# A change to a kernel

A Trainium2 kernel in Tile for eight cores. Each change is traced through the code before it is run; then its result is given, and at the end why.

## The inputs

From the reference program:

~~~python
kernel_name = 'mk_adaln_d1_jaxref_r4_de4731'
~~~

The reference program's inputs, by name, type and shape, before any split over the cores:

~~~text
L0_attn_x: bfloat16 [4, 1024, 512]
L0_attn_qn_g: bfloat16 [512]
L0_attn_qn_b: bfloat16 [512]
L0_attn_kvn_g: bfloat16 [512]
L0_attn_kvn_b: bfloat16 [512]
L0_attn_Wq: bfloat16 [512, 512]
L0_attn_bq: bfloat16 [512]
L0_attn_Wkv: bfloat16 [512, 1024]
L0_attn_bkv: bfloat16 [1024]
L0_attn_Wo: bfloat16 [512, 512]
L0_attn_bo: bfloat16 [512]
L0_attn_ln_g: bfloat16 [32]
L0_attn_ln_b: bfloat16 [32]
L0_ffn_w_gate: bfloat16 [2048, 512]
L0_ffn_w_up: bfloat16 [2048, 512]
L0_ffn_w_down: bfloat16 [512, 2048]
L0_c: bfloat16 [4, 512]
L0_wmod: bfloat16 [512, 3072]
~~~

## The kernel

This version passes the check below.

~~~python
from contextlib import ExitStack
import numpy as np
import ml_dtypes
import concourse.bass as bass
from concourse import mybir
from concourse.libnrt import (
    TRN2_NUM_CORES_PER_NODE,
    PhysicalAddress,
    get_dma_mask_from_physical,
    logical_to_physical_core_id,
)
from concourse.kernels.custom_comms.operand import DstId, remote_transfer
BF = mybir.dt.bfloat16
F32 = mybir.dt.float32
I32 = mybir.dt.int32
ALU = mybir.AluOpType
AF = mybir.ActivationFunctionType
ET = mybir.EngineType
ALL = [list(range(8))]
NODE = TRN2_NUM_CORES_PER_NODE
SHIFT = 36.0
GOOD = 8 * 8192 - 0.5
SCALE = 32.0 ** -0.5
def input_shard_spec():
    b = ("core_a", "core_b")
    e = ("core_a", "core_b", "hbm")
    return {
        "L0_attn_x": (b, None, None),
        "L0_ffn_w_gate": (e, None),
        "L0_ffn_w_up": (e, None),
        "L0_ffn_w_down": (None, e),
    }
def _tables():
    bf = ml_dtypes.bfloat16
    f = np.float32
    ident = np.eye(128, dtype=f)
    blk = np.kron(np.eye(4, dtype=f), np.ones((32, 32), f))
    cen = ident - blk / 32.0
    rot = np.zeros((128, 128), f)
    for i in range(64):
        rot[2 * i, 2 * i + 1] = -1.0
        rot[2 * i + 1, 2 * i] = 1.0
    cr = cen @ rot
    sel = np.kron(np.eye(4, dtype=f), np.ones((32, 1), f))
    selb = np.zeros((128, 512), f)
    for h in range(64):
        selb[h, 32 * (h % 16):32 * (h % 16) + 32] = 1.0
    consts = np.concatenate([ident, cen.T, cr.T, sel, selb], axis=1).astype(bf)
    freq = (np.arange(0, 32, 2, dtype=f) / f(32)) * np.log(f(30000.0)).astype(f)
    trig, mask = [], []
    for p in range(2):
        pos = (2 * np.arange(512) + p).astype(f)
        ang = (pos[:, None] * freq[None, :]).astype(f).astype(np.float64)
        ang = np.tile(np.repeat(ang, 2, axis=1), (1, 4)).T
        k = np.arange(128)[:, None]
        q = np.arange(128)[None, :]
        own = (k <= q).astype(f)
        oth = (k <= q).astype(f) if p == 1 else (k < q).astype(f)
        trig.append(np.concatenate([np.cos(ang), np.sin(ang)], axis=1))
        mask.append(np.concatenate([own, oth], axis=1))
    core = np.zeros((8, 4, 132), f)
    for r in range(8):
        core[r, r // 2, 0:128] = 1.0
        core[r, :, 128] = 0.25 if r in (0, 1, 6, 7) else 0.0
        core[r, :, 129] = 1.0 if r in (4, 5) else 0.0
    return consts, np.concatenate(trig, axis=0).astype(f), np.concatenate(mask, axis=0).astype(bf), core.reshape(32, 132)
def _phys(arm, rank):
    me = arm.logical
    return logical_to_physical_core_id(me - me % 8 + rank, arm.node_id_4, trn_type="TRN2")
def _send(cc, arm, rank, sem, src, dst):
    pd = _phys(arm, rank)
    mask = get_dma_mask_from_physical(arm.pa.phys, pd)
    pa = PhysicalAddress.from_phys(pd)
    cc.remote_dma_fused([remote_transfer(
        dst_ids=[DstId(rid=pa.rid, pnc=pa.pnc)], dma_engine_mask=mask,
        remote_sem=sem.sem, src=src, dst=dst)])
def _nmask(arm, src_rank, dst_rank):
    return bin(get_dma_mask_from_physical(_phys(arm, src_rank), _phys(arm, dst_rank))).count("1")
def kernel(tc, ins, outs):
    nc = tc.nc
    I = {k[3:]: v[:] for k, v in ins.items()}
    PE, V, S, G, SY = nc.tensor, nc.vector, nc.scalar, nc.gpsimd, nc.sync
    consts_np, trig_np, mask_np, core_np = _tables()
    d_const = nc.inline_tensor(consts_np, name="tab_const")
    d_trig = nc.inline_tensor(trig_np, name="tab_trig")
    d_mask = nc.inline_tensor(mask_np, name="tab_mask")
    d_core = nc.inline_tensor(core_np, name="tab_core")
    pid = nc.sync.partition_id()
    par = pid % 2
    PSUM = bass.MemoryType.PSUM
    with ExitStack() as es:
        pool = es.enter_context(tc.sbuf_pool(name="sb", bufs=1))
        wk = es.enter_context(tc.sbuf_pool(name="wk", bufs=2))
        psa = es.enter_context(tc.tile_pool(name="psa", bufs=3, space=PSUM))
        psv = es.enter_context(tc.tile_pool(name="psv", bufs=1, space=PSUM))
        pss = es.enter_context(tc.tile_pool(name="pss", bufs=2, space=PSUM))
        def sb(name, shape, dt=BF):
            return pool.tile(shape, dt, name=name)
        def pA(shape=(128, 512), dt=F32):
            return psa.tile(list(shape), dt, name="pa", tag="pa")
        def pS(shape=(128, 2, 512), dt=F32):
            return pss.tile(list(shape), dt, name="ps", tag="ps")
        x_sb = sb("x_sb", [128, 4, 512])
        rows = sb("rows", [40, 128])
        cst = sb("cst", [128, 900])
        trig = sb("trig", [128, 2, 512], F32)
        mtab = sb("mtab", [128, 2, 128])
        wm = sb("wm", [128, 4, 1024])
        wms = sb("wms", [128, 4, 256])
        core = sb("core", [4, 132], F32)
        wq = sb("wq", [128, 4, 512])
        wkk = sb("wkk", [128, 4, 512])
        wv = sb("wv", [128, 4, 512])
        wo = sb("wo", [128, 4, 512])
        wgu = sb("wgu", [128, 2, 2, 512])
        wg, wu = wgu[:, 0], wgu[:, 1]
        wd = sb("wd", [128, 4, 256])
        brow = sb("brow", [1, 1024])
        mine = sb("mine", [128, 3072])
        ev = [sb(f"ev{i}", [128, 8, 1024]) for i in range(3)]
        KV = 4 * 256 + 2 * 528
        kv = [sb(f"kv{f}", [128, KV]) for f in range(2)]
        kvr = [sb(f"kvr{f}", [128, KV]) for f in range(2)]
        fl_s = sb("fl_s", [1, 16], F32)
        fl_r = sb("fl_r", [1, 8, 16], F32)
        mm_s = sb("mm_s", [4, 2, 256])
        mm_r = sb("mm_r", [4, 8, 2, 256])
        ys = nc.dram_tensor("ys_gather", [4, 4, 128, 2, 512], BF, kind="Internal")
        ys2 = nc.dram_tensor("ys_again", [4, 4, 128, 2, 512], BF, kind="Internal")
        cc = es.enter_context(tc.collective(
            replica_groups=ALL, shared_outs=[*[e[:] for e in ev], *[k[:] for k in kvr], mm_r[:], fl_r[:], ys[:], ys2[:]], sems=12))
        with tc.manual_schedule(engines={ET.PE, ET.Activation, ET.DVE, ET.SP}):
            def v4(ap):
                return ap.rearrange("(k p) -> k p", p=128)
            G.dma_start(out=rows[0:16, :], in_=I["c"].rearrange("b (k p) -> (b k) p", p=128))
            SY.dma_start(out=cst[:], in_=d_const[:, :])
            wmv = I["wmod"].rearrange("(k p) n -> p k n", p=128)
            SY.dma_start(out=wm[:, :, 512:1024], in_=wmv[:, :, 512:1024])
            SY.dma_start(out=core[:], in_=d_core[bass.ds(pid * 4, 4), :])
            SY.dma_start(out=x_sb[:], in_=I["attn_x"][0].rearrange("(j p two) d -> p j (two d)", j=4, two=2)[:, :, bass.ds(par * 512, 512)])
            SY.dma_start(out=wm[:, :, 0:512], in_=wmv[:, :, 0:512])
            wkvv = I["attn_Wkv"].rearrange("(k p) n -> p k n", p=128)
            for i, n in enumerate(["attn_qn_g", "attn_qn_b", "attn_kvn_g", "attn_kvn_b", "attn_bq"]):
                G.dma_start(out=rows[16 + 4 * i:20 + 4 * i, :], in_=v4(I[n]))
            G.dma_start(out=rows[36:40, :], in_=v4(I["attn_bkv"][0:512]))
            lnrow = sb("lnrow", [2, 128])
            for i, n in enumerate(["attn_ln_g", "attn_ln_b"]):
                G.dma_start(out=lnrow[i:i + 1, :].rearrange("o (a d) -> o a d", a=4), in_=I[n].unsqueeze(0).unsqueeze(0).to_broadcast([1, 4, 32]))
            SY.dma_start(out=wg, in_=I["ffn_w_gate"].rearrange("(h p) d -> p h d", p=128))
            SY.dma_start(out=wu, in_=I["ffn_w_up"].rearrange("(h p) d -> p h d", p=128))
            SY.dma_start(out=wkk[:], in_=wkvv[:, :, 0:512])
            SY.dma_start(out=wd[:], in_=I["ffn_w_down"].rearrange("(k p) n -> p k n", p=128))
            SY.dma_start(out=wq[:], in_=I["attn_Wq"].rearrange("(k p) n -> p k n", p=128))
            SY.dma_start(out=trig[:], in_=d_trig[bass.ds(par * 128, 128), :].rearrange("p (c t) -> p c t", c=2))
            SY.dma_start(out=wv[:], in_=wkvv[:, :, 512:1024])
            SY.dma_start(out=wms[:], in_=wmv[:, :, bass.ds(pid * 256 + 1024, 256)])
            SY.dma_start(out=mtab[:], in_=d_mask[bass.ds(par * 128, 128), :].rearrange("p (c t) -> p c t", c=2))
            G.dma_start(out=brow[:, 0:512], in_=I["attn_bkv"][512:1024].unsqueeze(0))
            G.dma_start(out=brow[:, 512:1024], in_=I["attn_bo"].unsqueeze(0))
            SY.dma_start(out=wo[:], in_=I["attn_Wo"].rearrange("(k p) n -> p k n", p=128))
            ident = cst[:, 0:128]
            cenT = cst[:, 128:256]
            crT = cst[:, 256:384]
            sel = cst[:, 384:388]
            selb = cst[0:64, 388:900]
            ones_r = sb("ones_r", [1, 128])
            V.memset(ones_r[:], 1.0)
            for f in range(2):
                V.memset(kv[f][:, 1024:KV].rearrange("p (j h e) -> p j h e", j=2, h=16)[:, :, :, 32:33], 1.0)
            st1 = sb("st1", [128, 4, 2], F32)
            st2 = sb("st2", [128, 4, 2], F32)
            h_sb = sb("h_sb", [128, 4, 512])
            hnT = sb("hnT", [128, 4, 512])
            ca1 = sb("ca1", [128, 512])
            sa = sb("sa", [128, 512])
            c16 = sb("c16", [128, 16], F32)
            s_hi = sb("s_hi", [128, 4, 4])
            s_lo = sb("s_lo", [128, 4, 4])
            sbb = sb("sbb", [128, 4, 128])
            onehot = sb("onehot", [4, 128])
            nshift = sb("nshift", [128, 1], F32)
            V.memset(nshift[:], -SHIFT)
            ones_c = sb("ones_c", [128, 1], F32)
            V.memset(ones_c[:], 1.0)
            ones_cb = sb("ones_cb", [128, 1])
            V.memset(ones_cb[:], 1.0)
            V.memset(fl_s[:], 0.0)
            def stats(j, src, st):
                bs = wk.tile([128, 6], F32, name="bs")
                V.bn_stats(out=bs[:], in_=src[:, j, :])
                V.bn_aggr(out=st[:, j, :], in_=bs[:])
            def rsq_steps(v, y, t, it=2):
                V.tensor_scalar(out=t[:].bitcast(I32), in0=v.bitcast(I32), scalar1=1, scalar2=None, op0=ALU.logical_shift_right)
                yield
                V.tensor_scalar(out=y[:].bitcast(I32), in0=t[:].bitcast(I32), scalar1=-1.0, scalar2=float(0x5F3759DF), op0=ALU.mult, op1=ALU.add)
                yield
                for _ in range(it):
                    V.tensor_tensor(out=t[:], in0=y[:], in1=y[:], op=ALU.mult)
                    yield
                    V.scalar_tensor_tensor(out=t[:], in0=t[:], scalar=-0.5, in1=v, op0=ALU.mult, op1=ALU.mult)
                    yield
                    V.scalar_tensor_tensor(out=y[:], in0=t[:], scalar=1.5, in1=y[:], op0=ALU.add, op1=ALU.mult)
                    yield
            def run(*gens):
                gens = list(gens)
                while gens:
                    for g in list(gens):
                        try:
                            next(g)
                        except StopIteration:
                            gens.remove(g)
            def chain(*gens):
                for g in gens:
                    yield from g
            def rstd4(st, nm):
                v = wk.tile([128, 4], F32, name="rsv")
                y, t = sb("rs_y" + nm, [128, 4], F32), sb("rs_t" + nm, [128, 4], F32)
                V.tensor_scalar(out=v[:], in0=st[:, :, 1], scalar1=1e-5, scalar2=0.0, op0=ALU.add, op1=ALU.add)
                return y, rsq_steps(v[:], y, t)
            pc = pA((128, 16), BF)
            PE.transpose(pc[:], rows[0:16, :], ident[0:16, 0:16])
            pob = pA((128, 4), F32)
            ohc = sb("ohc", [128, 4], F32)
            V.tensor_copy(out=c16[:], in_=pc[:])
            th = sb("th", [128, 16], F32)
            S.activation(out=th[:], in_=c16[:], func=AF.Tanh, scale=0.5)
            V.tensor_copy(out=onehot[:], in_=core[:, 0:128])
            PE.matmul(pob[:], lhsT=onehot[:], rhs=ident[0:4, 0:4], start=True, stop=True)
            sl = sb("sl", [128, 16], F32)
            sown = sb("sown", [128, 4, 4], F32)
            sown1 = sb("sown1", [128, 4], F32)
            shv = s_hi[:].rearrange("p k b -> p b k")
            V.scalar_tensor_tensor(out=sl[:], in0=th[:], scalar=1.0, in1=c16[:], op0=ALU.add, op1=ALU.mult)
            V.tensor_copy(out=ohc[:], in_=pob[:])
            V.tensor_scalar(out=shv, in0=sl[:].rearrange("p (b k) -> p b k", b=4), scalar1=0.5, scalar2=0.0, op0=ALU.mult, op1=ALU.add)
            stats(0, x_sb, st1)
            V.tensor_tensor(out=sown[:], in0=s_hi[:], in1=ohc[:].unsqueeze(1).to_broadcast([128, 4, 4]), op=ALU.mult)
            V.reduce_sum(out=sown1[:], in_=sown[:], axis=mybir.AxisListType.X)
            V.tensor_copy(out=sbb[:], in_=sown1[:].unsqueeze(2).to_broadcast([128, 4, 128]))
            for j in range(1, 4):
                stats(j, x_sb, st1)
            r1, g1 = rstd4(st1, "a")
            run(g1)
            V.scalar_tensor_tensor(out=s_lo[:].rearrange("p k b -> p b k"), in0=sl[:].rearrange("p (b k) -> p b k", b=4), scalar=0.5, in1=shv, op0=ALU.mult, op1=ALU.subtract)
            for m, dst in ((1, ca1), (0, sa)):
                p = pA()
                for k in range(4):
                    PE.matmul(p[:], lhsT=sbb[:, k, :], rhs=wm[:, k, 512 * m:512 * m + 512], start=k == 0, stop=k == 3)
                if m == 1:
                    S.add(out=dst[:], in_=p[:], add=1.0)
                else:
                    S.copy(out=dst[:], in_=p[:])
            for j in (3, 0, 1, 2):
                V.tensor_scalar(out=h_sb[:, j], in0=x_sb[:, j], scalar1=st1[:, j, 0:1], scalar2=r1[:, j:j + 1], op0=ALU.subtract, op1=ALU.mult)
            G.tensor_tensor(out=h_sb[:, 3], in0=h_sb[:, 3], in1=ca1[:], op=ALU.mult)
            G.tensor_tensor(out=h_sb[:, 3], in0=h_sb[:, 3], in1=sa[:], op=ALU.add)
            colt = sb("colt", [128, 26], F32)
            pc = pA((128, 48), BF)
            PE.transpose(pc[:, 0:40], rows[0:40, :], ident[0:40, 0:40])
            PE.transpose(pc[:, 40:42], lnrow[:], ident[0:2, 0:2])
            V.tensor_copy(out=colt[:], in_=pc[:, 16:42])
            qg, qb, kg, kb = (colt[:, 4 * i:4 * i + 4] for i in range(4))
            lng, lnb = colt[:, 24:25], colt[:, 25:26]
            qkb = sb("qkb", [128, 2, 4])
            V.tensor_copy(out=qkb[:, 0], in_=qb)
            V.tensor_copy(out=qkb[:, 1], in_=kb)
            for h in range(2):
                pt = pA((128, 1024), BF)
                for n, w in enumerate((wg, wu)):
                    for k in range(4):
                        PE.transpose(pt[:, n * 512 + k * 128:n * 512 + k * 128 + 128], w[:, h, 128 * k:128 * k + 128], ident)
                S.copy(out=mine[:, 1024 * h:1024 * h + 1024], in_=pt[:])
            for j in range(4):
                if j < 3:
                    V.tensor_tensor(out=h_sb[:, j], in0=h_sb[:, j], in1=ca1[:], op=ALU.mult)
                    V.tensor_tensor(out=h_sb[:, j], in0=h_sb[:, j], in1=sa[:], op=ALU.add)
                stats(j, h_sb, st2)
            waits = []
            pt = pA((128, 1024), BF)
            for h in range(2):
                for k in range(4):
                    PE.transpose(pt[:, h * 512 + k * 128:h * 512 + k * 128 + 128], wd[:, k, 128 * h:128 * h + 128], ident)
            S.mul(out=mine[:, 2048:3072], in_=pt[:], mul=0.5)
            for i in range(3):
                n = cc.remote_dma_broadcast_einops(ev[i][:], mine[:, 1024 * i:1024 * i + 1024], remote_sem=cc.sems[7 + i], repeat="R p f -> S p R f")
                waits.append((cc.sems[7 + i], n, ev[i][:]))
            pb = pA((128, 8), F32)
            bqk = sb("bqk", [128, 8], F32)
            for g in range(4):
                for k in range(4):
                    PE.matmul(pb[:, 4 + g:5 + g], lhsT=wkk[:, k, 128 * g:128 * g + 128], rhs=qkb[:, 1, k:k + 1], start=k == 0, stop=k == 3)
            for k in range(4):
                G.tensor_scalar(out=wkk[:, k], in0=wkk[:, k], scalar1=kg[:, k:k + 1], scalar2=0.0, op0=ALU.mult, op1=ALU.add)
            for g in range(4):
                for k in range(4):
                    PE.matmul(pb[:, g:g + 1], lhsT=wq[:, k, 128 * g:128 * g + 128], rhs=qkb[:, 0, k:k + 1], start=k == 0, stop=k == 3)
            for k in range(4):
                G.tensor_scalar(out=wq[:, k], in0=wq[:, k], scalar1=qg[:, k:k + 1], scalar2=0.0, op0=ALU.mult, op1=ALU.add)
            bv2 = sb("bv2", [1, 512])
            def v_prep():
                pv = pA((1, 512), F32)
                for k in range(4):
                    PE.matmul(pv[:], lhsT=qkb[:, 1, k:k + 1], rhs=wv[:, k, :], start=k == 0, stop=False)
                PE.matmul(pv[:], lhsT=ones_r[:, 0:1], rhs=brow[:, 0:512], start=False, stop=True)
                S.copy(out=bv2[:], in_=pv[:])
                for k in range(4):
                    G.tensor_scalar(out=wv[:, k], in0=wv[:, k], scalar1=kg[:, k:k + 1], scalar2=0.0, op0=ALU.mult, op1=ALU.add)
            v_prep()
            if True:
                pm = pA((4, 256), F32)
                for i in range(8):
                    PE.matmul(pm[:], lhsT=(s_hi if i < 4 else s_lo)[:, i % 4, :], rhs=wms[:, i % 4, :], start=i == 0, stop=i == 7)
                m0 = wk.tile([4, 256], F32, name="xh")
                m1 = wk.tile([4, 256], F32, name="xh")
                m2 = wk.tile([4, 256], F32, name="m2", bufs=1)
                S.copy(out=m0[:], in_=pm[:])
            r2, g2_ = rstd4(st2, "b")
            run(g2_)
            for j in range(4):
                hn = wk.tile([128, 512], BF, name="hn")
                V.tensor_scalar(out=hn[:], in0=h_sb[:, j], scalar1=st2[:, j, 0:1], scalar2=r2[:, j:j + 1], op0=ALU.subtract, op1=ALU.mult)
                pt = pA((128, 4, 128), BF)
                for k in range(4):
                    PE.transpose(pt[:, k, :], hn[:, 128 * k:128 * k + 128], ident)
                S.copy(out=hnT[:, :, 128 * j:128 * j + 128], in_=pt[:])
            V.tensor_tensor(out=bqk[:], in0=pb[:], in1=colt[:, 16:24], op=ALU.add)
            ep = sb("ep", [128, 4], F32)
            V.tensor_tensor(out=ep[:], in0=st2[:, :, 0], in1=st2[:, :, 0], op=ALU.mult)
            V.tensor_tensor(out=ep[:], in0=ep[:], in1=st2[:, :, 1], op=ALU.add)
            V.tensor_scalar(out=ep[:], in0=ep[:], scalar1=1e-20, scalar2=512.0 * SCALE / 1e-5, op0=ALU.max, op1=ALU.mult)
            V.reciprocal(out=ep[:], in_=ep[:])
            def mod_dve():
                V.tensor_scalar(out=m1[:], in0=m0[:], scalar1=0.0, scalar2=2.0, op0=ALU.is_ge, op1=ALU.mult)
                V.scalar_tensor_tensor(out=m2[:], in0=m0[:], scalar=-1.0, in1=m0[:], op0=ALU.mult, op1=ALU.max)
                V.tensor_scalar(out=m2[:], in0=m2[:], scalar1=core[:, 128:129], scalar2=0.0, op0=ALU.max, op1=ALU.add)
                V.tensor_scalar(out=m1[:], in0=m1[:], scalar1=-1.0, scalar2=0.0, op0=ALU.add, op1=ALU.add)
                V.tensor_tensor(out=m0[:], in0=m1[:], in1=m2[:], op=ALU.mult)
                V.tensor_scalar(out=m0[:], in0=m0[:], scalar1=core[:, 129:130], scalar2=0.0, op0=ALU.add, op1=ALU.add)
                V.tensor_copy(out=mm_s[:, 0], in_=m0[:])
                V.tensor_tensor(out=mm_s[:, 1], in0=m0[:], in1=mm_s[:, 0], op=ALU.subtract)
                n0 = cc.remote_dma_broadcast_einops(mm_r[:].rearrange("p r c n -> p r (c n)"), mm_s[:].rearrange("p c n -> p (c n)"), remote_sem=cc.sems[0], repeat="R p f -> S p R f")
                waits.append((cc.sems[0], n0, mm_r[:]))
                yield
            run(mod_dve())
            qT = sb("qT", [128, 4, 512])
            kTv = [kv[f][:, 0:1024].rearrange("p (g t) -> p g t", g=4) for f in range(2)]
            vAv = [kv[f][:, 1024:KV].rearrange("p (j h e) -> p j h e", j=2, h=16) for f in range(2)]
            kTr = [kvr[f][:, 0:1024].rearrange("p (g t) -> p g t", g=4) for f in range(2)]
            vAr = [kvr[f][:, 1024:KV].rearrange("p (j h e) -> p j h e", j=2, h=16) for f in range(2)]
            Q = {}
            def proj(w, f):
                wt, off = (wkk, 4) if w == "k" else (wq, 0)
                t0 = 256 * f
                t1 = wk.tile([128, 4, 256], BF, name="t1")
                t2 = wk.tile([128, 4, 256], BF, name="t2")
                tr = [trig[:, c, t0:t0 + 256].unsqueeze(1).to_broadcast([128, 2, 256]) for c in range(2)]
                for gp in range(2):
                    pa = pA((128, 2, 256))
                    A = wk.tile([128, 2, 256], F32, name="Aqk", bufs=3)
                    for g in (2 * gp, 2 * gp + 1):
                        for k in range(4):
                            PE.matmul(pa[:, g % 2], lhsT=wt[:, k, 128 * g:128 * g + 128], rhs=hnT[:, k, t0:t0 + 256], start=k == 0, stop=k == 3)
                    for g in (2 * gp, 2 * gp + 1):
                        S.activation(out=A[:, g % 2], in_=pa[:, g % 2], func=AF.Identity, bias=bqk[:, off + g:off + g + 1])
                    G.tensor_tensor(out=t2[:, 2 * gp:2 * gp + 2], in0=A[:], in1=tr[1], op=ALU.mult)
                    V.tensor_tensor(out=t1[:, 2 * gp:2 * gp + 2], in0=A[:], in1=tr[0], op=ALU.mult)
                Q[w, f] = (t1, t2)
                yield
            def rot(w, f):
                t1, t2 = Q[w, f]
                pr = pS((128, 4, 256))
                if f == 0:
                    rc = wk.tile([128, 4, 256], F32, name="rc" + w, bufs=1)
                elif w == "k":
                    rc = wgu[:].rearrange("p a b d -> p (a b d)").bitcast(F32).rearrange("p (g t) -> p g t", g=4)
                else:
                    rc = wkk[:].rearrange("p a d -> p (a d)").bitcast(F32).rearrange("p (g t) -> p g t", g=4)
                sq = wk.tile([128, 4, 256], BF, name="sq" + w, bufs=1)
                for gp in range(2):
                    PE.matmul(pr[:, 2 * gp:2 * gp + 2], lhsT=cenT, rhs=t1[:, 2 * gp:2 * gp + 2], start=True, stop=False)
                    PE.matmul(pr[:, 2 * gp:2 * gp + 2], lhsT=crT, rhs=t2[:, 2 * gp:2 * gp + 2], start=False, stop=True)
                S.activation(out=sq[:], in_=pr[:], func=AF.Square)
                S.copy(out=rc[:], in_=pr[:])
                Q[w, f] = (rc, sq)
                yield
            def var(f):
                pq = pA((128, 2, 2, 16))
                vv = wk.tile([128, 2, 2, 16], F32, name="vv", bufs=1)
                for i, w in enumerate("kq"):
                    rc, sq = Q[w, f]
                    for j in range(2):
                        for g in range(4):
                            PE.matmul(pq[:, j, i, 4 * g:4 * g + 4], lhsT=sq[:, g, 128 * j:128 * j + 128], rhs=sel, start=True, stop=True)
                V.scalar_tensor_tensor(out=vv[:].rearrange("p j w h -> p j (w h)"), in0=pq[:].rearrange("p j w h -> p j (w h)"), scalar=1.0 / 32.0,
                                       in1=ep[:, 2 * f:2 * f + 2].unsqueeze(2).to_broadcast([128, 2, 32]), op0=ALU.mult, op1=ALU.add)
                y = wk.tile([128, 2, 2, 16], F32, name="rs_yqk", bufs=1)
                t = wk.tile([128, 2, 2, 16], F32, name="rs_tqk", bufs=1)
                yield from (rsq_steps(vv[:].rearrange("p j w h -> p (j w h)"), y[:].rearrange("p j w h -> p (j w h)"), t[:].rearrange("p j w h -> p (j w h)")))
                rr = wk.tile([128, 2, 2, 2, 16], BF, name="rr", bufs=1)
                V.tensor_copy(out=rr[:, :, :, 0, :], in_=y[:])
                V.tensor_tensor(out=rr[:, :, :, 1, :], in0=y[:], in1=rr[:, :, :, 0, :], op=ALU.subtract)
                Q["rr", f] = rr
                yield
            def bct(f):
                rr = Q["rr", f]
                prr = pA((64, 2, 128), BF)
                for j in range(2):
                    PE.transpose(prr[:, j, :], rr[:, j].rearrange("p w c h -> p (w c h)"), ident)
                rrT = wk.tile([64, 256], BF, name="rrT", bufs=1)
                V.tensor_copy(out=rrT[:], in_=prr[:].rearrange("h j t -> h (j t)"))
                Q["rrT", f] = rrT
                yield
            def scale(w, f):
                rrT, rc = Q["rrT", f], Q[w, f][0]
                o = 0 if w == "k" else 32
                t0 = 256 * f
                for gp in range(2):
                    pg = pA((128, 2, 256))
                    for g2 in range(2):
                        g = 2 * gp + g2
                        PE.matmul(pg[:, g2], lhsT=selb[o:o + 32, 128 * g:128 * g + 128], rhs=rrT[o:o + 32, :], start=True, stop=True, tile_position=(o, 0))
                    if w == "k":
                        V.scalar_tensor_tensor(out=kTv[f][:, 2 * gp:2 * gp + 2, :], in0=pg[:], scalar=lng, in1=rc[:, 2 * gp:2 * gp + 2], op0=ALU.mult, op1=ALU.mult)
                    else:
                        q_ = wk.tile([128, 2, 256], F32, name="Aqk", bufs=3)
                        V.scalar_tensor_tensor(out=q_[:], in0=pg[:], scalar=lng, in1=rc[:, 2 * gp:2 * gp + 2], op0=ALU.mult, op1=ALU.mult)
                        V.tensor_scalar(out=qT[:, 2 * gp:2 * gp + 2, t0:t0 + 256], in0=q_[:], scalar1=lnb, scalar2=0.0, op0=ALU.add, op1=ALU.add)
                    yield
            def v_gen(f):
                for j in range(2):
                    pa = pA()
                    for k in range(4):
                        PE.matmul(pa[:], lhsT=hnT[:, k, 256 * f + 128 * j:256 * f + 128 * j + 128], rhs=wv[:, k, :], start=k == 0, stop=False)
                    PE.matmul(pa[:], lhsT=ones_r[:], rhs=bv2[:], start=False, stop=True)
                    S.copy(out=vAv[f][:, j, :, 0:32], in_=pa[:].rearrange("p (h e) -> p h e", h=16))
                    yield
            def exchange(f):
                for arm in tc.SwitchCoreId([ET.Pool], n=NODE):
                    r = arm.logical % 8
                    _send(cc, arm, r ^ 1, cc.sems[1 + f], kv[f][:], kvr[f][:])
                    cc.wait_inc(cc.sems[1 + f], _nmask(arm, r ^ 1, r), acquire=[kvr[f][:]])
                yield
            ga = sb("ga", [128, 512], F32)
            gb = sb("gb", [128, 512], F32)
            cbsb = sb("cbsb", [128, 8], F32)
            x2 = sb("x2", [128, 4, 512], F32)
            def mod_rest():
                for s0, dst in ((0, ga), (6, gb)):
                    p = pA()
                    for c in range(2):
                        PE.matmul(p[:], lhsT=onehot[:], rhs=mm_r[:, s0:s0 + 2, c, :], start=c == 0, stop=c == 1)
                    S.copy(out=dst[:], in_=p[:])
                    yield
                pc = pA((128, 8))
                for i in range(8):
                    s0 = (4 if i < 4 else 2) + (i % 4) // 2
                    for c in range(2):
                        PE.matmul(pc[:, i:i + 1], lhsT=mm_r[:, s0, c, 128 * (i % 2):128 * (i % 2) + 128], rhs=onehot[:, 0:1], start=c == 0, stop=c == 1)
                V.tensor_copy(out=cbsb[:], in_=pc[:])
                yield
            lall = sb("lall", [128, 4, 2, 8], F32)
            h2T = h_sb
            def normalise(po, hh, atok, l):
                ao = wk.tile([128, 8, 33], F32, name="ao")
                V.tensor_copy(out=ao[:], in_=po[:])
                V.reciprocal(out=l, in_=ao[:, :, 32])
                V.tensor_tensor(out=atok[:, :, 2 * hh:2 * hh + 2, :].rearrange("p g r e -> p r g e"),
                                in0=ao[:, :, 0:32].rearrange("p (r g) e -> p r g e", r=2),
                                in1=l.rearrange("p (r g) -> p r g", r=2).unsqueeze(3).to_broadcast([128, 2, 4, 32]), op=ALU.mult)
            def out_proj(jq, atok):
                pt = pA((128, 4, 128), BF)
                for g in range(4):
                    PE.transpose(pt[:, g, :], atok[:, g].rearrange("p r e -> p (r e)"), ident)
                aT = wk.tile([128, 4, 128], BF, name="aT")
                V.tensor_copy(out=aT[:], in_=pt[:])
                yield
                yield
                pa = pA()
                for g in range(4):
                    PE.matmul(pa[:], lhsT=aT[:, g, :], rhs=wo[:, g, :], start=g == 0, stop=False)
                PE.matmul(pa[:], lhsT=ones_r[:], rhs=brow[:, 512:1024], start=False, stop=True)
                tf = wk.tile([128, 512], F32, name="Aqk", bufs=3)
                V.tensor_tensor(out=tf[:], in0=pa[:], in1=ga[:], op=ALU.mult)
                V.tensor_tensor(out=x2[:, jq], in0=tf[:], in1=x_sb[:, jq], op=ALU.add)
                yield jq
            def attn(jqs):
                units = [(jq, hh) for jq in jqs for hh in range(2)]
                state = {}
                todo = []
                def av(job):
                    jq, hh, n, n_kb, s, j, pt = job
                    if n == 0:
                        state["po"] = psv.tile([128, 8, 33], F32, name="po", tag="pv")
                    po = state["po"]
                    vt = (vAv, vAr)[s][j // 2]
                    for rr in range(2):
                        for g in range(4):
                            PE.matmul(po[:, rr * 4 + g, :], lhsT=pt[:, rr, g, :], rhs=vt[:, j % 2, 4 * g + 2 * hh + rr, :],
                                      start=n == 0 and rr == 0 and g == 0, stop=n == n_kb - 1 and rr == 1 and g == 3, skip_group_check=True)
                    if n == n_kb - 1:
                        if hh == 0:
                            state["atok"] = wk.tile([128, 4, 4, 32], BF, name="hn")
                        normalise(po, hh, state["atok"], lall[:, jq, hh, :])
                        if hh == 1:
                            state["out"] = out_proj(jq, state["atok"])
                masks = []
                def mask(pt, s):
                    pv_ = pt[:].rearrange("p r g q -> p (r g) q")
                    V.tensor_tensor(out=pv_, in0=pv_, in1=mtab[:, s, :].unsqueeze(1).to_broadcast([128, 8, 128]), op=ALU.mult)
                def out_step():
                    if "out" in state:
                        try:
                            return next(state["out"])
                        except StopIteration:
                            del state["out"]
                for jq, hh in units:
                    kbs = [(s, j) for j in range(jq, -1, -1) for s in (0, 1)]
                    for n, (s, j) in enumerate(kbs):
                        kt = (kTv, kTr)[s][j // 2]
                        ps = pS()
                        for g in range(4):
                            for rr in range(2):
                                r = 2 * hh + rr
                                PE.matmul(ps[:, rr, 128 * g:128 * g + 128], lhsT=kt[32 * r:32 * r + 32, g, 128 * (j % 2):128 * (j % 2) + 128],
                                          rhs=qT[32 * r:32 * r + 32, g, 128 * jq:128 * jq + 128], start=True, stop=True, tile_position=(32 * r, 0))
                        pt = wk.tile([128, 2, 4, 128], BF, name="pt", bufs=6)
                        S.activation(out=pt[:].rearrange("p r g q -> p r (g q)"), in_=ps[:], func=AF.Exp, scale=SCALE, bias=nshift[:])
                        if j == jq:
                            masks.append((pt, s))
                        todo.append((jq, hh, n, len(kbs), s, j, pt))
                        done = out_step()
                        if len(todo) > (3 if jq else 1):
                            av(todo.pop(0))
                        while len(masks) > (1 if jq and j == jq else 0):
                            mask(*masks.pop(0))
                        yield done
                while masks:
                    mask(*masks.pop(0))
                while todo:
                    done = out_step()
                    av(todo.pop(0))
                    yield done
                while "out" in state:
                    yield out_step()
            def ln2(j):
                st = wk.tile([128, 2], F32, name="st3")
                bs = wk.tile([128, 6], F32, name="bs")
                V.bn_stats(out=bs[:], in_=x2[:, j])
                V.bn_aggr(out=st[:], in_=bs[:])
                yield
                v = wk.tile([128, 1], F32, name="rsv2")
                r, t = wk.tile([128, 1], F32, name="rs_y2"), wk.tile([128, 1], F32, name="rs_t2")
                V.tensor_scalar(out=v[:], in0=st[:, 1:2], scalar1=1e-5, scalar2=0.0, op0=ALU.add, op1=ALU.add)
                for i, _ in enumerate(rsq_steps(v[:], r, t)):
                    if i % 4 == 3:
                        yield
                xh = wk.tile([128, 512], BF, name="xh")
                V.tensor_scalar(out=xh[:], in0=x2[:, j], scalar1=st[:, 0:1], scalar2=r[:], op0=ALU.subtract, op1=ALU.mult)
                for _ in range((1, 2, 2, 8)[j]):
                    yield
                pt = pA((128, 4, 128), BF)
                for g in range(4):
                    PE.transpose(pt[:, g, :], xh[:, 128 * g:128 * g + 128], ident)
                for g in range(4):
                    V.tensor_scalar(out=h2T[:, g, 128 * j:128 * j + 128], in0=pt[:, g, :], scalar1=cbsb[:, g:g + 1], scalar2=cbsb[:, 4 + g:5 + g], op0=ALU.mult, op1=ALU.add)
                yield
            ov = outs[0][:].rearrange("b (j t) d -> j b (t d)", j=4)
            oi = outs[0][0].rearrange("(j p two) d -> j two p d", j=4, two=2)
            def store(jt, y):
                SY.dma_start(out=oi[jt, 0], in_=hnT[:, jt])
                SY.dma_start(out=oi[jt, 1], in_=y[jt, 0, :, 1, :])
                SY.dma_start(out=ov[jt, 1:4], in_=y[jt, 1:4].rearrange("b p two d -> b (p two d)"))
            def some(g, n):
                for _ in range(n):
                    try:
                        next(g)
                    except StopIteration:
                        return
                    yield
            def send_y(jt, sem):
                for arm in tc.SwitchCoreId([ET.Pool, ET.SP], n=NODE):
                    r = arm.logical % 8
                    if r:
                        _send(cc, arm, 0, cc.sems[sem], hnT[:, jt], ys[jt, r // 2, :, r % 2, :])
                    else:
                        cc.wait_inc(cc.sems[sem], sum(_nmask(arm, q, 0) for q in range(1, 8)), acquire=[ys[jt]])
                        store(jt, ys)
            gTv = wm[:].rearrange("p k (a t) -> p (k a) t", t=256)
            wide = {"on": False, "n": 0}
            def ffn(jt, send=True):
                gT = gTv[:, :, 128 * (jt % 2):128 * (jt % 2) + 128]
                pend = []
                def gate():
                    for u, tt, pp in pend:
                        V.scalar_tensor_tensor(out=tt[:], in0=tt[:], scalar=1.0, in1=pp[:, 0, :], op0=ALU.add, op1=ALU.mult)
                        V.tensor_tensor(out=gT[:, u:u + 2, :], in0=tt[:].rearrange("p (h t) -> p h t", h=2), in1=pp[:, 1, :].rearrange("p (h t) -> p h t", h=2), op=ALU.mult)
                    pend.clear()
                for u in range(0, 16, 2):
                    wide["n"] += 1
                    if wide["on"] and wide["n"] % 3:
                        pp = pS((128, 2, 256))
                    else:
                        pp = pA((128, 2, 256))
                    for q in range(2):
                        for i in range(2):
                            h, R = (u + i) // 8, (u + i) % 8
                            for k in range(4):
                                c0 = 512 * q + 128 * k
                                PE.matmul(pp[:, q, 128 * i:128 * i + 128], lhsT=ev[h][:, R, c0:c0 + 128], rhs=h2T[:, k, 128 * jt:128 * jt + 128], start=k == 0, stop=k == 3)
                        if not q:
                            gate()
                            yield 0.55, 0.13
                    tt = wk.tile([128, 256], BF, name="tt", bufs=3)
                    S.activation(out=tt[:], in_=pp[:, 0, :], func=AF.Tanh, scale=0.5)
                    pend.append((u, tt, pp))
                    yield 0.55, 0.13
                gate()
                pa = pA()
                for i in range(16):
                    h, R = i // 8, i % 8
                    PE.matmul(pa[:], lhsT=gT[:, i, :], rhs=ev[2][:, R, 512 * h:512 * h + 512], start=i == 0, stop=i == 15)
                    if i % 2 == 1 and i < 15:
                        yield 0.55, 0.0
                tf = wk.tile([128, 512], F32, name="Aqk", bufs=3)
                V.tensor_tensor(out=tf[:], in0=pa[:], in1=gb[:], op=ALU.mult)
                V.tensor_tensor(out=hnT[:, jt], in0=tf[:], in1=x2[:, jt], op=ALU.add)
                if send:
                    send_y(jt, 3 + jt)
                yield 0.55, 0.0
            run(chain(proj("k", 0), proj("q", 0), rot("k", 0), proj("k", 1), rot("q", 0), proj("q", 1)))
            for sem, n, ap in reversed(waits):
                cc.wait_inc(sem, n, acquire=[ap])
            run(var(0), chain(rot("k", 1), v_gen(0)))
            run(chain(rot("q", 1), bct(0), scale("k", 0)))
            run(exchange(0))
            run(var(1), scale("q", 0))
            att = attn((0, 1, 2, 3))
            fill = chain(v_gen(1), bct(1), scale("k", 1), exchange(1), mod_rest(), scale("q", 1))
            norms, ready = [], []
            t_pe = t_act = 0.0
            steps = 0
            live = True
            last = None
            def step(q):
                try:
                    return next(q[0])
                except StopIteration:
                    q.pop(0)
                    return None
            while live or norms or len(ready) > 1 or (ready and last is None):
                if live and (t_act <= t_pe + 0.9 or not ready):
                    try:
                        done = next(att)
                        t_pe = max(t_pe, t_act - 1.0) + 0.5
                        t_act = max(t_act, t_pe) + 1.0
                    except StopIteration:
                        live, done = False, None
                        okm = wk.tile([128, 64], BF, name="okm", bufs=1)
                        lf = lall[:].rearrange("p j h r -> p (j h r)")
                        V.tensor_scalar(out=okm[:], in0=lf, scalar1=1e-34, scalar2=1.0, op0=ALU.is_ge, op1=ALU.mult)
                        V.scalar_tensor_tensor(out=okm[:], in0=lf, scalar=1e30, in1=okm[:], op0=ALU.is_le, op1=ALU.mult)
                        wide["on"] = True
                    steps += 1
                    for _ in range(1):
                        if fill is not None and next(fill, "end") == "end":
                            fill = None
                    if done is not None:
                        norms.append((done, ln2(done)))
                    tick = True
                else:
                    tick = not live
                    if ready:
                        c = step(ready)
                        if c:
                            t_pe, t_act = t_pe + c[0], t_act + c[1]
                if tick and norms:
                    jt, g = norms[0]
                    if next(g, "end") == "end":
                        norms.pop(0)
                        ready.append(ffn(jt))
                        if jt == 3:
                            last = 3
            ffb = chain(*ready)
            run(some(ffb, 4))
            pf = psv.tile([1, 64], F32, name="pf", tag="pv")
            PE.matmul(pf[:], lhsT=ones_cb[:], rhs=okm[:], start=True, stop=True)
            V.reduce_sum(out=fl_s[:, 0:1], in_=pf[:], axis=mybir.AxisListType.X)
            nf = cc.remote_dma_broadcast_einops(fl_r[:], fl_s[:], remote_sem=cc.sems[10], repeat="R p f -> S p R f")
            cc.wait_inc(cc.sems[10], nf, acquire=[fl_r[:]])
            run(some(ffb, 8))
            ftot = wk.tile([1, 1], F32, name="ftot", bufs=1)
            fbad = wk.tile([1, 1], I32, name="fbad", bufs=1)
            V.reduce_sum(out=ftot[:], in_=fl_r[:, :, 0], axis=mybir.AxisListType.X)
            V.tensor_scalar(out=fbad[:], in0=ftot[:], scalar1=GOOD, scalar2=1.0, op0=ALU.is_lt, op1=ALU.mult)
            run(ffb)
            bad = nc.values_load(fbad[0:1, 0:1], min_val=0, max_val=1)
            with tc.If(bad != 0):
                mT = wk.tile([128, 2, 128], F32, name="Aqk", bufs=3)
                mneg = wk.tile([128, 2, 128], F32, name="Aqk", bufs=3)
                pm = pA((128, 2, 128), BF)
                for c in range(2):
                    PE.transpose(pm[:, c, :], mtab[:, c, :], ident)
                V.tensor_copy(out=mT[:], in_=pm[:])
                V.tensor_scalar(out=mneg[:], in0=mT[:], scalar1=1e30, scalar2=-1e30, op0=ALU.mult, op1=ALU.add)
                for jq in range(4):
                    kbs = [(c, j) for j in range(jq + 1) for c in (0, 1)]
                    w = 128 * len(kbs)
                    atok = wk.tile([128, 4, 4, 32], BF, name="hn")
                    for hh in range(2):
                        po = psv.tile([128, 8, 33], F32, name="po", tag="pv")
                        for i in range(8):
                            rr, g = i // 4, i % 4
                            r = 2 * hh + rr
                            ps = pS((128, 1024))
                            for n, (c, j) in enumerate(kbs):
                                kt = (kTv, kTr)[c][j // 2]
                                PE.matmul(ps[:, 128 * n:128 * n + 128], lhsT=qT[32 * r:32 * r + 32, g, 128 * jq:128 * jq + 128],
                                          rhs=kt[32 * r:32 * r + 32, g, 128 * (j % 2):128 * (j % 2) + 128], start=True, stop=True, tile_position=(32 * r, 0))
                            ss = wk.tile([128, 1024], F32, name="rck", bufs=1)
                            V.tensor_copy(out=ss[:, 0:w], in_=ps[:, 0:w])
                            dg = ss[:, w - 256:w].rearrange("p (c t) -> p c t", c=2)
                            V.tensor_tensor(out=dg, in0=dg, in1=mT[:], op=ALU.mult)
                            V.tensor_tensor(out=dg, in0=dg, in1=mneg[:], op=ALU.add)
                            mx = wk.tile([128, 1], F32, name="mx")
                            V.reduce_max(out=mx[:], in_=ss[:, 0:w], axis=mybir.AxisListType.X)
                            V.tensor_scalar(out=mx[:], in0=mx[:], scalar1=-SCALE, scalar2=0.0, op0=ALU.mult, op1=ALU.add)
                            pp = wk.tile([128, 1024], BF, name="pt", bufs=6)
                            S.activation(out=pp[:, 0:w], in_=ss[:, 0:w], func=AF.Exp, scale=SCALE, bias=mx[:])
                            pt_ = pA((128, 8, 128), BF)
                            for n in range(len(kbs)):
                                PE.transpose(pt_[:, n, :], pp[:, 128 * n:128 * n + 128], ident)
                            pT = wk.tile([128, 8, 128], BF, name="pt", bufs=6)
                            V.tensor_copy(out=pT[:, 0:len(kbs)], in_=pt_[:, 0:len(kbs)])
                            for n, (c, j) in enumerate(kbs):
                                PE.matmul(po[:, i, :], lhsT=pT[:, n, :], rhs=(vAv, vAr)[c][j // 2][:, j % 2, 4 * g + r, :],
                                          start=i == 0 and n == 0, stop=i == 7 and n == len(kbs) - 1, skip_group_check=True)
                        normalise(po, hh, atok, lall[:, jq, hh, :])
                    run(out_proj(jq, atok))
                for jt in range(4):
                    run(ln2(jt))
                    run(ffn(jt, send=False))
                for arm in tc.SwitchCoreId([ET.Pool, ET.SP], n=NODE):
                    r = arm.logical % 8
                    if r:
                        for jt in range(4):
                            _send(cc, arm, 0, cc.sems[11], hnT[:, jt], ys2[jt, r // 2, :, r % 2, :])
                    else:
                        cc.wait_inc(cc.sems[11], 4 * sum(_nmask(arm, q, 0) for q in range(1, 8)), acquire=[ys2[:]])
                        for jt in range(4):
                            store(jt, ys2)
~~~

## The check

Each version is built for the chip and then run in the instruction-level simulator with its race detector on. The run must end, and the outputs must be finite and agree with the reference within bounds. A version can fail by a data race, a semaphore race, a deadlock, NaN or inf, wrong values, a read of memory that it has not written, or a refusal by the build. The simulator fills memory that was never written with NaN and refuses most reads of bytes that still belong to an earlier tile. Tile gives a tile its slot at its first write; tiles of one tag take their slots in the order in which the code first writes them, while other ready work may be reordered; a deadlock over slots is found when the kernel is built. The race detector takes semaphore waits and drains, with what follows from them, as order. Queue order serves between TensorE's matmuls and transposes, except in the row-tile case below; on another engine it does not order a compute instruction's write after an earlier compute instruction's read, whatever the distance. It also counts as data races, when nothing orders them, two engines on one PSUM bank and 32-partition quadrant, reads included; two matmuls from different row tiles of one tiling mode into one bank and quadrant; and two Pool instructions in which different Q7 cores both read or both write the same 16 partitions, the cores being counted from each operand's start partition. A wait on an engine's compute instruction covers its earlier compute instructions. Most reads of SBUF or PSUM bytes last written under another tensor's name are refused, padding included.

## Change 1, to the kernel above

~~~diff
--- before.py
+++ after.py
@@ -419,6 +419,7 @@
                     for g2 in range(2):
                         g = 2 * gp + g2
                         PE.matmul(pg[:, g2], lhsT=selb[o:o + 32, 128 * g:128 * g + 128], rhs=rrT[o:o + 32, :], start=True, stop=True, tile_position=(o, 0))
+                    yield
                     if w == "k":
                         V.scalar_tensor_tensor(out=kTv[f][:, 2 * gp:2 * gp + 2, :], in0=pg[:], scalar=lng, in1=rc[:, 2 * gp:2 * gp + 2], op0=ALU.mult, op1=ALU.mult)
                     else:
@@ -479,6 +480,7 @@
                 for g in range(4):
                     PE.matmul(pa[:], lhsT=aT[:, g, :], rhs=wo[:, g, :], start=g == 0, stop=False)
                 PE.matmul(pa[:], lhsT=ones_r[:], rhs=brow[:, 512:1024], start=False, stop=True)
+                yield
                 tf = wk.tile([128, 512], F32, name="Aqk", bufs=3)
                 V.tensor_tensor(out=tf[:], in0=pa[:], in1=ga[:], op=ALU.mult)
                 V.tensor_tensor(out=x2[:, jq], in0=tf[:], in1=x_sb[:, jq], op=ALU.add)
~~~

### Trace

1. Hunk one, in `scale(w, f)`: a `yield` between the two `PE.matmul(pg[:, g2], ...)` and the Vector ops that read `pg` (tag `pa`, three PSUM slots) and write `kTv[f]` or `qT`. Each call now yields four times, not two. Hunk two, in `out_proj`: a `yield` between the output matmuls into `pa` and the ops that read `pa`, `ga` and write `x2[:, jq]`. No semaphore, shape or index changes.

2. `scale` before attention. `run(chain(rot("q", 1), bct(0), scale("k", 0)))` holds one chain, so its instruction order is unchanged. In `run(var(1), scale("q", 0))` the extra trips only interleave Vector steps of `var(1)`. That generator opens one `pa` tile, `pq`, and reads it on its first trip. At most `pq`, `pg`, `pg` fill three slots, with `pq` read at once. `run` exhausts both generators, so `qT[:, :, 0:256]` is written before `attn` starts.

3. `scale` inside `fill`. The list is `chain(v_gen(1), bct(1), scale("k", 1), exchange(1), mod_rest(), scale("q", 1))`, advanced by `for _ in range(1)` only in the branch that first calls `next(att)`. So att step i precedes fill step i, one for one.
   Before: 1-2 `v_gen`, 3 `bct`, 4-5 `scale k`, 6 exchange, 7 `ga`, 8 `gb`, 9 `cbsb`, 10-11 `scale q`.
   After: 1-2 `v_gen`, 3 `bct`, 4 k matmuls gp0, 5 k Vector gp0, 6 k matmuls gp1, 7 k Vector gp1, 8 exchange, 9 `ga`, 10 `gb`, 11 `cbsb`, 12 q matmuls gp0, 13 q Vector gp0, 14 q matmuls gp1, 15 q Vector gp1.

4. Att steps. Each unit has 2(jq+1) steps: jq=0 takes 1-4, jq=1 takes 5-12, jq=2 takes 13-24, jq=3 takes 25-40.

5. Does `ga` still precede its reader? The last jq=0 job pops at step 7, where `todo` first exceeds three, and creates `state["out"]`. Transposes run at 8, an empty trip at 9, matmuls at 10, and the read of `ga` now at 11. Fill step 9 writes `ga`, so that order holds. `cbsb` at fill 11 precedes the `norms.append` of the same iteration.

6. Do `kT` and `vA` for f=1 arrive in time? First use is j=2, at step 13. `kTv[1]` is finished at fill 7, and `exchange(1)` is issued at fill 8 with its acquire of `kvr[1]`. Both precede step 13.

7. Does `qT` for f=1 arrive in time? Step 13 has jq=2 and issues `rhs=qT[32 * r:32 * r + 32, g, 128 * jq:128 * jq + 128]`, columns 256:384, for g=0..3. The only writer of columns 256:512 is `V.tensor_scalar(out=qT[:, 2 * gp:2 * gp + 2, t0:t0 + 256], ...)` with f=1. It now runs at fill 13 for g=0,1 and fill 15 for g=2,3. Att step 13 comes before both; formerly fill 10 and 11 came before it. Nothing else writes those columns.

8. Could dependency tracking or reordering rescue the read? Tracking follows written order, so the later write becomes a write after that read. With `manual_schedule` on PE and DVE nothing defers the matmul to a later producer. At step 13 all four g slices are unwritten; at steps 14 and 15 g=2,3 still are, because fill 15 follows att 15. The tile as a whole has its slot from `scale("q", 0)`, so the build has no unallocated tile to reject, only unwritten columns.

9. Could slots lock at build first? A held `pg` or output `pa` spans one att step. In it, at most one fill `pa`, a transpose tile, one or two `ffn` `pp` tiles or the `pa` of the down projection in `ffn` are open. The extra tiles' blocked users would have to sit ahead of the held reader on Vector; `gate` lags its tile, and the `t_act`/`t_pe` pacing gives only about one or two `ffn` trips between att steps. No cycle is seen.

10. The extra trip of `out_proj` returns None and delays `done` by one step; the next `state["out"]` is at least eight steps later, so none is overwritten. The fallback's `run(out_proj(jq, atok))` simply drains it.

11. Weighing: the read in step 7 is fixed by program order on every schedule, for every core. The memory is NaN-filled and unwritten, so the refused read at the first jq=2 score matmul is met before NaN could spread through Exp to the output. The forecast is a read of never-written memory.

Verdict before the run: it reads memory that it has not written, or goes out of bounds (chance of passing: 4 in 100).

### Result

The version read memory that it had not written, or went out of bounds.

~~~text
concourse.bass_interp.WorkerFailure: Worker process crashed during simulation: 1 (exit code 1), 2 (exit code 1), 3 (exit code 1), 4 (exit code 1), 5 (exit code 1), 6 (exit code 1), 7 (exit code 1), 8 (exit code 1)
Worker 1 raised RuntimeError: Attempt to read data for sbuf tensor qT_438 (id: 80) accessed memory that's uninitialized
(The other workers' errors are in this exception's `raised`, and on stderr.)
~~~

## Trying a fix

Step 7 found this: the message names `qT_438` as uninitialized, the columns written by `scale("q", 1)` at fill 13 and 15. The repair must fit fifteen fill trips into twelve attention steps; two per step does, and still leaves an attention step inside every split.

~~~diff
--- before.py
+++ after.py
@@ -664,5 +664,5 @@
                         wide["on"] = True
                     steps += 1
-                    for _ in range(1):
+                    for _ in range(2):
                         if fill is not None and next(fill, "end") == "end":
                             fill = None
~~~

The `qT` writes now come at steps 7 and 8, before step 13; `ga` comes at 5, before its read at 11, and `exchange(1)` at 4, after its sources. Matmul and Vector trips stay apart (4/5, 6/7, 12/13, 14/15). The risk is `pa` slots: held output tile, one pending `pp` and one transpose fill exactly three, so a hidden deadlock is possible but unlikely. Chance of passing: 85 in 100.

The patched version passed the check.

The run confirms that every write of `qT` now precedes its first read and that the feared slot deadlock does not arise; it was not run on a chip. The patch cures the fault and keeps both splits. It gives up the spread of `fill` over fifteen attention steps. The need to fit all fifteen trips into twelve attention steps holds only for the printed `chain` order, in which the last `qT` write is trip 15. By the same count, three trips run before the loop would put that write at step 12 (not run).

## Why change 1 failed

Dependency tracking follows written order: a writer written after a read only waits for that read and cannot supply it. Before the change the two f=1 writes of `qT` were protected only by the trip count, falling at trips 10 and 11 while jq=2 starts at attention step 13. Every earlier read of `qT` takes columns 0:256, which `scale("q", 0)` writes before attention. A chip would be harmed: the same instruction order would feed leftover SBUF bytes to the scores (not run).

The trace in hindsight. The forecast was right. Step 7 decided it, with the trip count in step 3 and the unit lengths in step 4, and these hold. Step 9 rests partly on a guess, the pacing of "about one or two `ffn` trips" between attention steps. The failing version did build and reach simulation, so the slot doubt is settled for it, and the patched version passed as well. The extra `out_proj` trip in steps 5 and 10 stands in the patched version too, which shows that it is harmless to the check.

To carry over. When a `yield` is added to a generator that is advanced in lockstep with a consumer, recount the trip of each write after it against the consumer's first read, because dependency tracking cannot order a read after a writer that is written later.
